# A change to a kernel

A Trainium2 kernel in raw Bass. Each change is traced through the code before it is run; then its result is given, and at the end why.

## The inputs

From the reference program:

~~~python
kernel_name = 'mk_metaformer_d1_conv_nhwc128_74a292'
~~~

The reference program's inputs, by name, type and shape:

~~~text
x: float32 [1, 384, 384, 128]
L0_conv_mask: float32 [1, 384, 384]
L0_conv_ln_g: float32 [128]
L0_conv_ln_b: float32 [128]
L0_conv_Wl: float32 [128, 128]
L0_conv_bl: float32 [128]
L0_conv_Wr: float32 [128, 128]
L0_conv_br: float32 [128]
L0_conv_Wgl: float32 [128, 128]
L0_conv_bgl: float32 [128]
L0_conv_Wgr: float32 [128, 128]
L0_conv_bgr: float32 [128]
L0_conv_cg: float32 [128]
L0_conv_cb: float32 [128]
L0_conv_Wo: float32 [128, 128]
L0_conv_bo: float32 [128]
L0_conv_Wg: float32 [128, 128]
L0_conv_bg: float32 [128]
L0_ffn_gate_w: float32 [64, 128]
L0_ffn_gate_b: float32 [64]
L0_ffn_weight1: float32 [64, 129, 512]
L0_ffn_weight2: float32 [64, 513, 128]
~~~

## The kernel

This version passes the check below. Parts that the changes do not touch are left out, as marked.

~~~python
import concourse.bass as bass
from concourse import mybir
from contextlib import ExitStack
F32 = mybir.dt.float32
F32R = mybir.dt.float32r
U32 = mybir.dt.uint32
ALU = mybir.AluOpType
ACT = mybir.ActivationFunctionType
AX = mybir.AxisListType
N = 384
C = 128
E, H, O, K = 64, 512, 128, 8
P = 128
T = N // P
TOKENS = N * N
HC = H // P
CW = 8
CG = C // CW
IB = 16
NB = N // IB
CONV_EPS1, CONV_EPS2 = 1e-6, 1e-5
LN_EPS = 1e-5
HALF = N // 2
GROUP = 4
# ... lines 25 to 30 left out
def after(eng, sem, count):
    if isinstance(count, int) and count <= 0:
        return
    eng.wait_ge(sem, count)
# ... lines 35 to 41 left out
    def number(self, more=0, each=1):
        return self.q * (self.body * each) + (self.k * each + more)
    def group(self, size, more=0):
        return self.q * (self.body // size) + (self.k // size + more)
    def exists(self):
        return not isinstance(self.q, int) or 0 <= self.number() < self.count
def steps(eng, step, count, body, lead, first=1, more=0):
    for n in range(-lead, first * body):
        step(Step(n // body, n % body, body, count))
    whole = count // body
    with eng.Fori(first, whole - 1) as q:
        for k in range(body):
            step(Step(q, k, body, count))
    for n in range((whole - 1) * body, (whole + 1) * body + more):
        step(Step(n // body, n % body, body, count))
def mk_metaformer(nc, x, mask, ln_g, ln_b, Wl, bl, Wr, br, Wgl, bgl, Wgr, bgr, cg, cb, Wo, bo, Wg, bg,
                  gate_w, gate_b, weight1, weight2, out):
    sides_d = nc.dram_tensor("sides_scratch", [2, CG, T, P, NB, IB * CW], F32).ap()
    prod_d = nc.dram_tensor("product_scratch", [C, N, N], F32).ap()
    xn_d = nc.dram_tensor("normal_scratch", [HALF, P, 2, T, C], F32).ap()
    x_rows = x.rearrange("a i (t p) c -> (a i) p t c", t=T)
    out_rows = out.rearrange("a i (t p) c -> (a i) p t c", t=T)
    out_tokens = out.rearrange("a i j c -> (a i j) c")
    def tensors(stack):
        def sb(name, shape, dt=F32):
            return stack.enter_context(nc.sbuf_tensor(name, shape, dt))
        def pb(name, shape, dt=F32):
            return stack.enter_context(nc.psum_tensor(name, shape, dt))
        def sem(name):
            return stack.enter_context(nc.semaphore(name))
        return sb, pb, sem
    with ExitStack() as keep:
# ... lines 74 to 80 stand in the diff
        with ExitStack() as early:
            sb, _, _ = tensors(early)
            w_hi = sb("w_hi", [C, 4 * C], F32R)
            w_lo = sb("w_lo", [C, 4 * C], F32R)
            mask_T = sb("mask_T", [P, T, N])
            prepare(nc, tensors, ident, w_hi, w_lo, wg_c, wo_c, bo_bc, gate_wT, gate_b2, mask_T,
# ... lines 87 to 102 stand in the diff
    column = "(c o) -> c o"
    with ExitStack() as stack:
        sb, pb, sem = tensors(stack)
# ... lines 106 to 116 left out
        ones = sb("ones", [P, P])
# ... lines 118 to 121 left out
        wop = sb("wop", [C, C])
# ... lines 123 to 125 left out
        ps_o = pb("ps_o", [P, C])
# ... lines 127 to 139 left out
        block = stack.enter_context(nc.Block())
# ... lines 141 to 159 left out
        def _(pool):
            pool.memset(ident[:], 0.0).then_inc(ident_done, 1)
            pool.wait_ge(ident_done, 1)
            pool.affine_select(out=ident[:], in_=ident[:], compare_op=ALU.not_equal, fill=1.0,
                               base=0, pattern=[[-1, P]], channel_multiplier=1).then_inc(ident_done, 1)
        @block.vector
        def _(dve):
# ... lines 167 to 172 left out
            dve.tensor_scalar(cb_wide[:], ones[:], cb_col[:], None, ALU.mult)
            dve.tensor_scalar(wp[:], w_all[:], g_col[:], None, ALU.mult)
            dve.tensor_scalar(wop[:], wo_raw[:], cg_col[:], None, ALU.mult).then_inc(folded, 1)
# ... lines 176 to 182 stand in the diff
            dve.tensor_copy(w_hi[:], wc[:, 0:4 * C]).then_inc(vec, 1)
            dve.wait_ge(vec, 3)
            dve.tensor_tensor(w_lo[:], wc[:, 0:4 * C], w_hi[:].bitcast(F32), ALU.subtract)
# ... lines 186 to 191 left out
        def _(pe):
# ... lines 193 to 254 left out
def half_variance(pool, st, s):
    pool.tensor_tensor(s[:, 1], st[:, :, 1], st[:, :, 4], ALU.subtract)
    pool.tensor_tensor(s[:, 2], st[:, :, 2], st[:, :, 5], ALU.add)
    pool.drain()
    pool.tensor_tensor(s[:, 0], s[:, 1], s[:, 1], ALU.mult)
    pool.tensor_scalar(s[:, 2], s[:, 2], 4.0 / C, 4 * LN_EPS, ALU.mult, ALU.add)
    pool.drain()
    pool.tensor_tensor(s[:, 1], s[:, 2], s[:, 0], ALU.add)
    pool.drain()
def project(nc, tensors, x_rows, sides_d, xn_d, ident, w_hi, w_lo, mask_T):
    U = IB
    AHEAD_STATS, AHEAD_NORM, AHEAD_T, AHEAD_SPLIT = 8, 3, 2, 1
    with ExitStack() as stack:
        sb, pb, sem = tensors(stack)
        xin = sb("xin", [P, U, T * C])
        st = sb("st", [P, U, T, 6])
# ... lines 271 to 275 left out
        gates = sb("gates", [P, 2 * T, 2 * C])
        stage = sb("stage", [P, 2, T, 2, CG, IB // 2, CW, 2])
# ... lines 278 to 291 left out
        gated = sem("p1_gated")
        stored = [sem(f"p1_stored{n}") for n in range(2)]
        block = stack.enter_context(nc.Block())
# ... lines 295 to 302 left out
            def store(b, buf, piece):
                t, side = divmod(piece, 2)
                if piece == 0:
                    sp.wait_ge(gated, (b + 1) * IB * T)
                sp.dma_start(sides_d[side, :, t, :, bass.ds(b, 1), :].rearrange("g p b n -> p g (b n)"),
                             stage[:, buf, t, side].rearrange("p g i c z -> p g (i c z)")).then_inc(stored[buf], 16)
# ... lines 309 to 368 left out
            def step(row):
                if (row + AHEAD_SPLIT).exists():
                    split(row + AHEAD_SPLIT)
                if row.exists():
                    gate(row)
                if (row + AHEAD_STATS).exists():
                    stats(row + AHEAD_STATS)
# ... lines 376 to 395 left out
            def step(row):
                if (row + AHEAD_STATS).exists() and row.k % 2 == 0:
                    scales(row + AHEAD_STATS)
# ... lines 399 to 422 left out
            def step(row):
                if row.exists():
                    projections(row, (0,))
                if (row + AHEAD_T).exists():
                    transposes(row + AHEAD_T)
                if row.exists():
                    projections(row, (1, 2))
            steps(pe, step, N, U, AHEAD_T)
        @block.scalar
        def _(act):
# ... lines 433 to 454 left out
            def step(row):
                if (row + AHEAD_SPLIT).exists():
                    upper(row + AHEAD_SPLIT)
                if (row + AHEAD_NORM).exists():
                    normalise(row + AHEAD_NORM)
# ... lines 460 to 483 stand in the diff
        def _(sp):
            def load(g, buf):
                for piece in range(2 * T):
                    side, t = divmod(piece, T)
                    after(sp, lo_done, (g - 1) * (2 * CW) + 2 * piece + 2 * min(piece, 1))
                    sp.dma_start(raw[:, buf, side, t].rearrange("p i c z -> p (i c z)"),
                                 sides_d[side, bass.ds(g, 1), t].rearrange("g p b n -> p (g b n)")
                                 ).then_inc(loaded[buf], 16)
            load(0, 0)
            load(1, 1)
            with sp.Fori(1, CG // 2) as gg:
                for buf in range(2):
                    load(gg * 2 + buf, buf)
# ... lines 497 to 501 left out
        def _(act):
            def upper(ch):
# ... lines 504 to 506 left out
                    after(act, loaded[1], (g + 1) // 2 * (16 * 2 * T))
# ... lines 508 to 520 stand in the diff
                if (ch + 1).exists():
# ... lines 522 to 529 stand in the diff
        @block.vector
        def _(dve):
            def lower(ch):
                for side in range(2):
                    dve.wait_ge(hi_done, ch.number(side + 1, 2))
                    if side == 0:
                        after(dve, summed, ch.number(-RT, RT))
                    dve.tensor_tensor(lo[ch.k % U][:, side].rearrange("p t (i z) -> p (t i) z", z=2), part(ch, side),
# ... lines 538 to 555 stand in the diff
                if not ch.exists():
# ... lines 557 to 564 stand in the diff
                        pe.matmul(ps[k * RT + r][:], hi[k][:, 0, t, at], hi[k][:, 1, t, :],
                                  start=(t == 0), stop=False)
                        pe.matmul(ps[k * RT + r][:], hi[k][:, 0, t, at], lo[k][:, 1, t, :],
                                  start=False, stop=False)
                        last = pe.matmul(ps[k * RT + r][:], lo[k][:, 0, t, at], hi[k][:, 1, t, :],
# ... lines 570 to 596 stand in the diff
        logits = sb("logits", [P, 2, GT])
        top_v = sb("top_v", [P, 2, K])
        top_i = sb("top_i", [P, 2, K], U32)
# ... lines 600 to 611 stand in the diff
        w1_in = sem("p3_w1")
        xn_in = [sem(f"p3_xn_in{n}") for n in range(XN)]
        scales_done = sem("p3_scales")
# ... lines 615 to 621 stand in the diff
        l_done = sem("p3_l")
        xcp_done = sem("p3_xcp")
# ... lines 624 to 630 stand in the diff
        exp_done = sem("p3_exp")
# ... lines 632 to 634 left out
        block = stack.enter_context(nc.Block())
        def slot(step):
            return step.k // BATCH % 2
# ... lines 638 to 656 stand in the diff
            def store(pair):
                k = pair.k
                sp.wait_ge(x1_done, pair.number(2, 2))
                sp.dma_start(out_pairs[bass.ds(pair.number(), 1)].rearrange("n p h t c -> p (n h t) c"),
                             x1[:, k].rearrange("p h (t c) -> p (h t) c", t=T)).then_inc(stored[k], 16)
            def load_normal(pair):
                after(sp, xT_done, pair.number(2 - 2 * XN, 2))
                sp.dma_start(xn[:, pair.k % XN].rearrange("p h t c -> p (h t c)"),
                             xn_d[bass.ds(pair.number(), 1)].rearrange("n p h t c -> p (n h t c)")
                             ).then_inc(xn_in[pair.k % XN], 16)
            def step(pair):
                if (pair + LOAD_XN).exists():
                    load_normal(pair + LOAD_XN)
                if (pair + LOAD).exists():
# ... lines 671 to 678 stand in the diff
                        sp.dma_start(w1_a[:, g], first_layer(weight1, g)).then_inc(w1_in, 16)
            steps(sp, step, HALF, U, LOAD, first=2)
            sp.wait_ge(w1_in, 16 * (GR // 2))
            for k in range(U):
# ... lines 683 to 696 stand in the diff
                pool.wait_ge(scales_done, seen.group(BATCH, 3))
                after(pool, x1T_done, pair.number(2 - 2 * X1N, 2))
                at = slice(columns(seen, 1, 0).start, columns(seen, 1, 1).stop)
                pool.tensor_tensor(x1n[:, pair.k % X1N].rearrange("p h t c -> p (h t) c"),
                                   x1[:, pair.k].rearrange("p h (t c) -> p (h t) c", c=C),
                                   small[:, slot(seen), 3, at].rearrange("p (n o) -> p n o", o=1)
                                   .broadcast_to([P, 2 * T, C]), ALU.mult).then_inc(x1n_done, 1)
# ... lines 704 to 718 stand in the diff
                better_root(pool, s[:, 3], s[:, 1], s[:, 0], s[:, 2]).then_inc(scales_done, 1)
                pool.drain()
            def keep_found(pair):
                g, place = pair.group(GROUP), pair.k // GROUP
                pool.wait_ge(top_found, pair.group(GROUP, 1))
                pool.tensor_copy(cand_v[:, bass.ds(g, 1), :].rearrange("p g k -> p (g k)"),
                                 top_v[:, place, :]).then_inc(kept, 1)
                pool.wait_ge(place_done, pair.group(GROUP, 1))
                pool.tensor_copy(cand_i[:, bass.ds(g, 1), :].rearrange("p g k -> p (g k)"),
                                 top_i[:, place, :]).then_inc(kept, 1)
            def step(pair):
                if (pair - ADD).exists():
                    for h in range(2):
                        residual(pair - ADD, h)
                if (pair - NORM1).exists():
                    x1_normalise(pair - NORM1)
                ended = pair - EXPS
                if ended.exists() and ended.k % GROUP == GROUP - 1:
                    keep_found(ended)
                first = pair - pair.k % BATCH
                if isinstance(pair.q, int) and pair.number() >= HALF + RECORD:
                    if pair.number() < HALF + RECORD + 2:
                        (variances, scales)[pair.number() - (HALF + RECORD)](pair)
                elif pair.k % BATCH < 2 and ((first - 1 + PRODUCT).exists() or (first - (RECORD + BATCH)).exists()):
                    (variances, scales)[pair.k % BATCH](pair)
            steps(pool, step, HALF, U, PRODUCT, first=2, more=8)
        @block.tensor
        def _(pe):
            def tokens(pair, h):
                pe.wait_ge(xn_in[pair.k % XN], pair.group(XN, 1) * 16)
                after(pe, xcp_done, pair.number(h, 2))
# ... lines 750 to 762 stand in the diff
                for t in range(T):
                    last = pe.matmul(ps_g[:, t * C:(t + 1) * C], xnT[pair.k % 2 * 2 + h][:, t * P:(t + 1) * P], wg_c[:],
# ... lines 765 to 773 stand in the diff
# ... lines 774 to 778 left out
                elif pair.number() == LATE:
                    after(pe, x1cp_done, pair.number(0, 2))
                    if h:
                        pe.wait_ge(xcp_done, 2 * HALF)
# ... lines 783 to 794 left out
# ... lines 795 to 809 stand in the diff
            def tokens(pair, h):
                act.wait_ge(xT_done, pair.number(h + 1, 2))
                after(act, g_done, pair.number(h - 3, 2))
                act.activation(xnT[pair.k % 2 * 2 + h][:], ps_x[:], ACT.Copy).then_inc(xcp_done, 1)
            def gate(pair, h):
# ... lines 815 to 820 stand in the diff
                bank = ps_x if late(pair) and h else ps_t
                act.activation(x1T[pair.k % 2 * 2 + h][:], bank[:], ACT.Copy).then_inc(x1cp_done, 1)
            def expert_logits(pair):
                unit, place = pair.k % GROUP, pair.k // GROUP
# ... lines 825 to 828 left out
                act.activation(logits[:, place, unit * N:(unit + 1) * N], ps_l[:],
                               ACT.Identity, bias=gate_b2[:]).then_inc(log_done, 1)
            def exponentials(pair):
                g, place = pair.group(GROUP), pair.k // GROUP
                act.wait_ge(neg_done, pair.group(GROUP, 1))
                act.wait_ge(place_done, pair.group(GROUP, 1))
                act.activation(logits[:, place, :], logits[:, place, :], ACT.Exp, bias=neg_max[:, place:place + 1],
                               accum_out=exp_sum[:, bass.ds(g, 1)]).then_inc(exp_done, 1)
# ... lines 837 to 843 stand in the diff
                    expert_logits(pair - LOGITS)
# ... lines 845 to 851 stand in the diff
            dve.wait_ge(st_set, 1)
# ... lines 853 to 881 stand in the diff
                dve.wait_ge(log_done, pair.number(1))
                after(dve, exp_done, pair.group(GROUP, -1))
                after(dve, kept, pair.group(GROUP, -1) * 2)
                dve.memset(neg_max[:, place:place + 1], 0.0)
                dve.max(top_v[:, place, :], logits[:, place, :]).then_inc(top_found, 1)
                dve.wait_ge(top_found, pair.group(GROUP, 1))
                dve.tensor_scalar(neg_max[:, place:place + 1], top_v[:, place, 0:1], -1.0, None,
                                  ALU.mult).then_inc(neg_done, 1)
            def places(pair):
# ... lines 891 to 913 stand in the diff
    SW = E // NW
    AHEAD2 = 2
    NC2 = 2 * NG * K
    with ExitStack() as stack:
        sb, pb, sem = tensors(stack)
# ... lines 919 to 924 left out
        place = sb("place", [E, NC2])
# ... lines 926 to 929 left out
        first = sb("first", [E, K])
        found = sb("found", [E, K])
        later = sb("later", [E, K])
        idx = sb("idx", [E, K])
# ... lines 934 to 938 left out
        topv = sb("topv", [E, K])
        xg = sb("xg", [E, K, C])
        xgn = sb("xgn", [E, K, C])
        junk = xgn[:].rearrange("e k c -> e (k c)")[:, 0:NC2]
        st = sb("st4", [E, K, 6])
        mean_var = sb("mean_var", [E, K, 2])
        half = sb("half4", [E, K])
# ... lines 946 to 962 stand in the diff
# ... lines 963 to 965 left out
        ps_p = pb("ps4_p", [C, E])
# ... lines 967 to 969 left out
        ps_oe = pb("ps4_oe", [E, O])
        ps_i = pb("ps4_i", [E, K * E])
        ps_r = [pb(f"ps4_r{n}", [E, 4 * C]) for n in range(2)]
# ... lines 973 to 976 left out
        pool_s = sem("p4_pool")
# ... lines 978 to 987 left out
        pT_s = sem("p4_pT")
# ... lines 989 to 1000 left out
        ibc_s = sem("p4_ibc")
        sel_s = sem("p4_sel")
# ... lines 1003 to 1006 left out
        block = stack.enter_context(nc.Block())
# ... lines 1008 to 1010 left out
        def _(sp):
# ... lines 1012 to 1022 left out
            for g in range(GR // 2):
                sp.dma_start(w1_b[:, g], first_layer(weight1, GR // 2 + g)).then_inc(w1_in[g], 16)
# ... lines 1025 to 1029 left out
        @block.gpsimd
        def _(pool):
# ... lines 1032 to 1040 stand in the diff
            pool.memset(b1[:], 0.0)
# ... lines 1042 to 1059 left out
        def _(dve):
            count = [0]
            def link(ins):
                count[0] += 1
                ins.then_inc(v, 1)
                dve.wait_ge(v, count[0])
# ... lines 1066 to 1104 left out
            dve.tensor_scalar(var_e[:], mean_var[:, :, 1], LN_EPS, None, ALU.add).then_inc(var_s, 1)
            dve.wait_ge(rstd_s, 1)
            link(dve.scalar_tensor_tensor(nbias[:], mean_var[:, :, 0], -1.0, rstd[:], ALU.mult, ALU.mult))
            for k in range(K):
                last = dve.tensor_scalar(xgn[:, k, :], xg[:, k, :], rstd[:, k:k + 1], nbias[:, k:k + 1],
                                         ALU.mult, ALU.add)
# ... lines 1111 to 1119 stand in the diff
            ins.then_inc(pooled_s, 1)
            dve.wait_ge(zeroed, 1)
            dve.wait_ge(pT_s, 1)
            for w in range(NW):
                last = dve.tensor_copy(spread[:, 0, w * SW::NW * SW + 1], ps_p[:, w::NW])
# ... lines 1125 to 1141 stand in the diff
            dve.wait_ge(l1_s, GR)
            dve.wait_ge(b_in, 32 * NW)
            dve.tensor_tensor(h_pre[:], ps_h[:], b1[:], ALU.add).then_inc(pre_s, 1)
# ... lines 1145 to 1148 left out
            last.then_inc(hTc_s, 1)
# ... lines 1150 to 1156 stand in the diff
                                         xg[:, 4 * n:4 * n + 4, :], ALU.add)
            last.then_inc(final_s, 1)
        @block.scalar
        def _(act):
            act.wait_ge(max_s, 1)
            act.activation(eg[:], mv[:].rearrange("e h g k -> e (h g) k")[:, :, 0], ACT.Exp,
                           bias=negm[:]).then_inc(exp_s, 1)
            act.activation(topv[:], v8[:], ACT.Exp, bias=negm[:]).then_inc(exp_s, 1)
            act.wait_ge(pre_s, 1)
            act.activation(h_pre[:], h_pre[:], ACT.Gelu).then_inc(gelu_s, 1)
        @block.tensor
# ... lines 1168 to 1174 stand in the diff
                pe.matmul(ps_h[rows, :], spread[:, 1, 0:EW], spread[:, 1, 0:H], start=True, stop=False)
            for w in range(NW):
# ... lines 1177 to 1183 stand in the diff
                    pe.wait_ge(w1_in[g - GR // 2], 16)
                w1 = places1[g]
                for x in range(EG):
                    e = g * EG + x
                    rows = slice(e % NW * EW, e % NW * EW + SW)
# ... lines 1189 to 1196 left out
            for g in range(GR):
                pe.wait_ge(w2_in[g], 16)
                for f in range(g * EG, (g + 1) * EG, NW):
                    for c in range(HC):
                        for e in range(f, f + NW):
                            w2 = places2[g][:, e % EG].rearrange("p (c o) -> p c o", c=HC)
                            rows = slice(e % NW * EW, e % NW * EW + SW)
# ... lines 1204 to 1207 left out
            pe.wait_ge(zeroed, 1)
# ... lines 1209 to 1215 stand in the diff
        'L0_conv_br', 'L0_conv_Wgl', 'L0_conv_bgl', 'L0_conv_Wgr', 'L0_conv_bgr', 'L0_conv_cg', 'L0_conv_cb',
# ... lines 1217 to 1236 left out
~~~

## The check

Each version is built for the chip and then run in the instruction-level simulator with its race detector on. The run must end, and the outputs must be finite and agree with the reference within bounds. A version can fail by a data race, a semaphore race, a deadlock, NaN or inf, wrong values, a read of memory that it has not written, or a refusal by the build. The simulator fills memory that was never written with NaN and refuses most reads of bytes that still belong to an earlier tile.

## Change 1, to the kernel above

~~~diff
--- before.py
+++ after.py
@@ -74,7 +74,7 @@
         sb, _, _ = tensors(keep)
         ident = sb("ident", [P, P])
         wg_c = sb("wg_c", [C, C])
-        wo_c = sb("wo_c", [C, C])
+        wo_c = sb("wo_c", [C, C + 1])
         bo_bc = sb("bo_bc", [P, C])
         gate_wT = sb("gate_wT", [C, E])
         gate_b2 = sb("gate_b2", [P, 1])
@@ -87,16 +87,17 @@
                     mask, ln_g, ln_b, (Wl, Wr, Wgl, Wgr, Wg), (bl, br, bgl, bgr, bg), cg, cb, Wo, bo,
                     gate_w, gate_b)
             project(nc, tensors, x_rows, sides_d, xn_d, ident, w_hi, w_lo, mask_T)
-        multiply(nc, tensors, sides_d, prod_d)
         sb, _, _ = tensors(keep)
+        squares_T = sb("squares_T", [P, T, N])
+        multiply(nc, tensors, sides_d, prod_d, ident, squares_T)
         cand_v = sb("cand_v", [P, NG, K])
         cand_i = sb("cand_i", [P, NG, K])
         exp_sum = sb("exp_sum", [P, NG])
         w1_a = sb("w1_a", [P, GR // 2, EG, H])
-        finish_rows(nc, tensors, x_rows, out_rows, prod_d, xn_d, ident, wg_c, wo_c, bo_bc, gate_wT, gate_b2,
+        finish_rows(nc, tensors, x_rows, out_rows, prod_d, xn_d, squares_T, ident, wg_c, wo_c, bo_bc, gate_wT, gate_b2,
                     cand_v, cand_i, exp_sum, w1_a, weight1)
-        experts(nc, tensors, out_tokens, ident, cand_v, cand_i, exp_sum, w1_a, weight1,
-                weight2)
+        experts(nc, tensors, out_tokens, ident, cand_v, cand_i, exp_sum, w1_a, squares_T,
+                weight1, weight2)
 def prepare(nc, tensors, ident, w_hi, w_lo, wg_c, wo_c, bo_bc, gate_wT, gate_b2, mask_T,
             mask, ln_g, ln_b, weights, biases, cg, cb, Wo, bo, gate_w, gate_b):
     NW = 5 * C
@@ -176,7 +177,8 @@
             dve.wait_ge(pe_done, 1)
             dve.scalar_tensor_tensor(wc[:, 0:4 * C], ps_a[:], 1.0 / C, wp[:, 0:4 * C], ALU.mult, ALU.add)
             dve.scalar_tensor_tensor(wg_c[:], ps_b[:], 1.0 / C, wp[:, 4 * C:], ALU.mult, ALU.add)
-            dve.scalar_tensor_tensor(wo_c[:], ps_o[:], 1.0 / C, wop[:], ALU.mult, ALU.add)
+            dve.memset(wo_c[:, C:C + 1], 2.0 / C)
+            dve.scalar_tensor_tensor(wo_c[:, 0:C], ps_o[:], 1.0 / C, wop[:], ALU.mult, ALU.add)
             dve.tensor_scalar(bo_bc[:], ps_bo[:], 0.5, None, ALU.mult)
             dve.tensor_scalar(gw_T[:], ps_g[:], 2.0, None, ALU.mult).then_inc(vec, 1)
             dve.wait_ge(vec, 2)
@@ -460,24 +462,31 @@
                 if row.exists():
                     sigmoids(row)
             steps(act, step, N, U, AHEAD_NORM)
-def multiply(nc, tensors, sides_d, prod_d):
+def multiply(nc, tensors, sides_d, prod_d, ident, squares_T):
     RT = N // P
     U = 2
-    DEEP = 3
-    BODY = U * DEEP
+    DEEP = 2
+    BODY = 4
     with ExitStack() as stack:
         sb, pb, sem = tensors(stack)
         raw = sb("raw", [P, 2, 2, T, N // 2, CW, 2])
         hi = [sb(f"hi{n}", [P, 2, T, N], F32R) for n in range(U)]
         lo = [sb(f"lo{n}", [P, 2, T, N], F32R) for n in range(U)]
         prod = sb("prod", [P, DEEP, RT, N])
+        pivot = squares_T
+        square = sb("square", [P, RT, N])
+        squares = sb("squares", [P, RT, N])
         ps = [pb(f"ps_p{n}", [P, N]) for n in range(U * RT)]
         loaded = [sem(f"p2_loaded{n}") for n in range(2)]
         hi_done = sem("p2_hi")
         lo_done = sem("p2_lo")
         summed = sem("p2_summed")
-        copied_a = sem("p2_copied_a")
-        copied_v = sem("p2_copied_v")
+        pivot_set = sem("p2_pivot")
+        copied = sem("p2_copied")
+        squared = sem("p2_squared")
+        cleared = sem("p2_cleared")
+        added = sem("p2_added")
+        turned = sem("p2_turned")
         stored = [sem(f"p2_stored{n}") for n in range(DEEP)]
         block = stack.enter_context(nc.Block())
         @block.sync
@@ -508,13 +517,11 @@
                 after(act, summed, ch.number(-RT, RT))
                 for side in range(2):
                     act.activation(hi[ch.k % U][:, side].rearrange("p t (i z) -> p (t i) z", z=2), part(ch, side), ACT.Copy).then_inc(hi_done, 1)
-            def copy(ch):
-                act.wait_ge(summed, ch.number(1, RT))
-                after(act, stored[ch.k % DEEP], ch.group(DEEP) * 16)
-                act.activation(prod[:, ch.k % DEEP, 0, :], ps[ch.k % U * RT][:], ACT.Copy).then_inc(copied_a, 1)
+            def squares_of(ch):
+                after(act, added, ch.number())
+                act.activation(square[:], prod[:, ch.k % DEEP], ACT.Square).then_inc(squared, 1)
             def store(ch):
-                act.wait_ge(copied_a, ch.number(1))
-                act.wait_ge(copied_v, ch.number(1))
+                act.wait_ge(copied, ch.number(1))
                 act.dma_start(prod_d[bass.ds(ch.number(), 1)].rearrange("c (r p) j -> p (c r) j", p=P),
                               prod[:, ch.k % DEEP]).then_inc(stored[ch.k % DEEP], 16)
             def step(ch):
@@ -522,8 +529,7 @@
                     upper(ch + 1)
                 if (ch - 1).exists():
                     store(ch - 1)
-                if ch.exists():
-                    copy(ch)
+                    squares_of(ch - 1)
             steps(act, step, C, BODY, 1, first=2)
             for n in range(DEEP):
                 act.wait_ge(stored[n], 16 * len(range(n, C, DEEP)))
@@ -538,18 +544,38 @@
                                       hi[ch.k % U][:, side].bitcast(F32).rearrange("p t (i z) -> p (t i) z", z=2),
                                       ALU.subtract).then_inc(lo_done, 1)
             def copy(ch):
-                for r in range(1, RT):
+                for r in range(RT):
                     dve.wait_ge(summed, ch.number(r + 1, RT))
-                    if r == 1:
+                    if isinstance(ch.q, int) and ch.number() == 0:
+                        dve.tensor_copy(pivot[:, r, :], ps[r][:]).then_inc(pivot_set, 1)
+                        dve.wait_ge(pivot_set, r + 1)
+                    if r == 0:
                         after(dve, stored[ch.k % DEEP], ch.group(DEEP) * 16)
-                    last = dve.tensor_copy(prod[:, ch.k % DEEP, r, :], ps[ch.k % U * RT + r][:])
-                last.then_inc(copied_v, 1)
+                        after(dve, squared, ch.number(1 - DEEP))
+                    last = dve.tensor_tensor(prod[:, ch.k % DEEP, r, :], ps[ch.k % U * RT + r][:], pivot[:, r, :],
+                                             ALU.subtract)
+                last.then_inc(copied, 1)
             def step(ch):
                 if (ch + 1).exists():
                     lower(ch + 1)
                 if ch.exists():
                     copy(ch)
             steps(dve, step, C, BODY, 1, first=2)
+            for r in range(RT):
+                dve.wait_ge(turned, r + 1)
+                dve.tensor_scalar(squares_T[:, :, r * P:(r + 1) * P], ps[r][:].rearrange("p (t i) -> p t i", t=T),
+                                  4.0 / C, 4 * LN_EPS, ALU.mult, ALU.add)
+        @block.gpsimd
+        def _(pool):
+            pool.memset(squares[:], 0.0).then_inc(cleared, 1)
+            pool.wait_ge(cleared, 1)
+            def step(ch):
+                if not ch.exists():
+                    return
+                pool.wait_ge(squared, ch.number(1))
+                pool.tensor_tensor(squares[:], squares[:], square[:], ALU.add).then_inc(added, 1)
+                pool.drain()
+            steps(pool, step, C, BODY, 0, first=2)
         @block.tensor
         def _(pe):
             def step(ch):
@@ -557,8 +583,7 @@
                     return
                 k = ch.k % U
                 pe.wait_ge(lo_done, ch.number(2, 2))
-                after(pe, copied_a, ch.number(1 - U))
-                after(pe, copied_v, ch.number(1 - U))
+                after(pe, copied, ch.number(1 - U))
                 for r in range(RT):
                     at = slice(r * P, (r + 1) * P)
                     for t in range(T):
@@ -570,27 +595,38 @@
                                          start=False, stop=(t == T - 1))
                     last.then_inc(summed, 1)
             steps(pe, step, C, BODY, 0, first=2)
-def finish_rows(nc, tensors, x_rows, out_rows, prod_d, xn_d, ident, wg_c, wo_c, bo_bc, gate_wT, gate_b2,
+            pe.wait_ge(copied, C)
+            pe.wait_ge(added, C)
+            for r in range(RT):
+                for t in range(T):
+                    last = pe.transpose(ps[r][:, t * P:(t + 1) * P], squares[:, r, t * P:(t + 1) * P], ident[:])
+                last.then_inc(turned, 1)
+def finish_rows(nc, tensors, x_rows, out_rows, prod_d, xn_d, squares_T, ident, wg_c, wo_c, bo_bc, gate_wT, gate_b2,
                 cand_v, cand_i, exp_sum, w1_a, weight1):
     U = 2 * GROUP
-    LOAD, PRODUCT, LOAD_X, TURN, WEIGH = 8, 7, 4, 2, 1
+    LOAD, PRODUCT, LOAD_X, TURN, WEIGH = 8, 7, 1, 2, 1
     ADD, RECORD, NORM1, TURN1, LOGITS, SEARCH, PLACES, EXPS = 1, 2, 8, 10, 11, 12, 13, 14
     BATCH = 4
-    XN, LOAD_XN = 4, 5
+    XN, LOAD_XN = 4, 4
+    STORE = 2
     X1N = 4
+    PR = 2
+    XR = 4
+    CY = C + 1
     x_pairs = x_rows.rearrange("(n h) p t c -> n p h t c", h=2)
     out_pairs = out_rows.rearrange("(n h) p t c -> n p h t c", h=2)
     prod_pairs = prod_d.rearrange("c (n h) j -> n c h j", h=2)
     with ExitStack() as stack:
         sb, pb, sem = tensors(stack)
-        prodT = [sb(f"prodT{n}", [C, 2, N]) for n in range(U)]
-        xin = sb("x3", [P, U, 2, T * C])
+        prodT = [sb(f"prodT{n}", [C, 2, N]) for n in range(PR)]
+        y_all = sb("y3", [P, U, 2, T * CY])
+        xin = sb("x3", [P, XR, 2, T * C])
         xn = sb("xn3", [P, XN, 2, T, C])
         xnT = [sb(f"xnT{n}", [C, N]) for n in range(4)]
         gates = sb("gates3", [P, 2, 2, T * C])
         branch = sb("branch", [P, 2, 2, T * C])
         x1 = sb("x1", [P, U, 2, T * C])
-        st = sb("st3", [P, 2, 2, BATCH, 2, T, 6])
+        st = sb("st3", [P, 2, BATCH, 2, T, 6])
         small = sb("small3", [P, 2, 4, 2 * BATCH * 2 * T])
         x1n = sb("x1n", [P, X1N, 2, T, C])
         x1T = [sb(f"x1T{n}", [C, N]) for n in range(4)]
@@ -600,12 +636,11 @@
         neg_max = sb("neg_max", [P, 2])
         ps_x = pb("ps3_x", [C, N])
         ps_g = pb("ps3_g", [P, N])
-        ps_o = [pb(f"ps3_o{n}", [P, N]) for n in range(2)]
-        ps_y = [pb(f"ps3_y{n}", [P, N]) for n in range(2)]
+        ps_y = [pb(f"ps3_y{n}", [P, T * CY]) for n in range(4)]
         ps_t = pb("ps3_t", [C, N])
         ps_l = pb("ps3_l", [P, N])
-        prod_in = [sem(f"p3_prod_in{n}") for n in range(U)]
-        x_in = [sem(f"p3_x_in{n}") for n in range(U)]
+        prod_in = [sem(f"p3_prod_in{n}") for n in range(PR)]
+        x_in = [sem(f"p3_x_in{n}") for n in range(XR)]
         stored = [sem(f"p3_stored{n}") for n in range(U)]
         kept = sem("p3_kept")
         st_set = sem("p3_st")
@@ -615,7 +650,6 @@
         x1_done = sem("p3_x1")
         x1n_done = sem("p3_x1n")
         xT_done = sem("p3_xT")
-        oT_done = sem("p3_oT")
         g_done = sem("p3_g")
         y_done = sem("p3_y")
         x1T_done = sem("p3_x1T")
@@ -624,7 +658,8 @@
         gate_done = sem("p3_gate")
         x1cp_done = sem("p3_x1cp")
         log_done = sem("p3_log")
-        o_stats = sem("p3_ostats")
+        y_kept = sem("p3_ykept")
+        one_set = sem("p3_one")
         x1_stats = sem("p3_x1stats")
         bias_done = sem("p3_bias")
         gated = sem("p3_gated")
@@ -638,19 +673,21 @@
         LATE = HALF - TURN - TURN1
         def late(pair):
             return isinstance(pair.q, int) and pair.number() >= LATE
+        def held(pair):
+            return (pair.k + 1) % U
         def columns(step, kind, h):
             at = ((kind * BATCH + step.k % BATCH) * 2 + h) * T
             return slice(at, at + T)
         @block.sync
         def _(sp):
             def load(pair):
-                k = pair.k
-                after(sp, y_done, pair.number(2 - 2 * U, 2))
+                k = pair.k % PR
+                after(sp, y_done, pair.number(2 - 2 * PR, 2))
                 sp.dma_start(prodT[k][:], prod_pairs[bass.ds(pair.number(), 1)].rearrange("n c h j -> c (n h) j")
                              ).then_inc(prod_in[k], 16)
             def load_x(pair):
-                k = pair.k
-                after(sp, x1_done, pair.number(2 - 2 * U, 2))
+                k = pair.k % XR
+                after(sp, x1_done, pair.number(2 - 2 * XR, 2))
                 sp.dma_start(xin[:, k].rearrange("p h (t c) -> p (h t) c", t=T),
                              x_pairs[bass.ds(pair.number(), 1)].rearrange("n p h t c -> p (n h t) c")
                              ).then_inc(x_in[k], 16)
@@ -671,8 +708,8 @@
                     load(pair + LOAD)
                 if (pair + LOAD_X).exists():
                     load_x(pair + LOAD_X)
-                if (pair - ADD).exists():
-                    store(pair - ADD)
+                if (pair - STORE).exists():
+                    store(pair - STORE)
                 if isinstance(pair.q, int) and HALF - 8 <= pair.number() < HALF - 8 + GR:
                     g, odd = divmod(pair.number() - (HALF - 8), 2)
                     if not odd:
@@ -683,14 +720,16 @@
                 sp.wait_ge(stored[k], 16 * (HALF // U))
         @block.gpsimd
         def _(pool):
+            ones_set = [0]
+            pool.wait_ge(st_set, 1)
             def residual(pair, h):
                 k = pair.k
                 pool.wait_ge(gated, pair.number(h + 1, 2))
                 if h == 0:
-                    pool.wait_ge(x_in[k], pair.group(U, 1) * 16)
+                    pool.wait_ge(x_in[k % XR], pair.group(XR, 1) * 16)
                     after(pool, stored[k], pair.group(U) * 16)
                     after(pool, x1n_done, pair.number(1 - U))
-                pool.tensor_tensor(x1[:, k, h, :], branch[:, k % 2, h, :], xin[:, k, h, :],
+                pool.tensor_tensor(x1[:, k, h, :], branch[:, k % 2, h, :], xin[:, k % XR, h, :],
                                    ALU.add).then_inc(x1_done, 1)
             def x1_normalise(pair):
                 seen = pair + RECORD
@@ -704,15 +743,37 @@
             def variances(step):
                 last = step - 1
                 if (last + PRODUCT).exists():
-                    pool.wait_ge(o_stats, (last + PRODUCT).number(2, 2))
+                    pool.wait_ge(y_kept, (last + PRODUCT).number(2, 2))
                 elif (last + (PRODUCT + 1 - BATCH)).exists():
-                    pool.wait_ge(o_stats, 2 * HALF)
+                    pool.wait_ge(y_kept, 2 * HALF)
                 if (last - RECORD).exists():
                     pool.wait_ge(x1_stats, (last - RECORD).number(2, 2))
                 elif (last - (RECORD + BATCH - 1)).exists():
                     pool.wait_ge(x1_stats, 2 * HALF)
                 s = small[:, slot(last)]
-                half_variance(pool, st[:, slot(last)].rearrange("p a u h t s -> p (a u h t) s"), s)
+                half = BATCH * 2 * T
+                half_variance(pool, st[:, slot(last)].rearrange("p u h t s -> p (u h t) s"), s[:, :, half:2 * half])
+                newest = last + PRODUCT
+                oldest = newest - (BATCH - 1)
+                skip, some = 0, BATCH
+                if isinstance(step.q, int):
+                    skip = min(max(0, -oldest.number()), BATCH)
+                    some = min(max(0, HALF - oldest.number()), BATCH)
+                    if some - skip < BATCH:
+                        pool.memset(s[:, 1, 0:half], 1.0).then_inc(one_set, 1)
+                        ones_set[0] += 1
+                        pool.wait_ge(one_set, ones_set[0])
+                if some > skip:
+                    rows = 2 * (some - skip)
+                    first = held(oldest) + skip
+                    means = y_all[:, first:first + some - skip].rearrange("p u h (t c) -> p (u h t) c", t=T)[:, :, C]
+                    at = slice(skip * 2 * T, some * 2 * T)
+                    pool.tensor_tensor(s[:, 0, at], means, means, ALU.mult)
+                    pool.drain()
+                    pool.tensor_tensor(s[:, 1, at].rearrange("p (r t) -> p r t", t=T),
+                                       squares_T[:, :, bass.ds((oldest + skip).number(0, 2), rows)].rearrange("p t r -> p r t"),
+                                       s[:, 0, at].rearrange("p (r t) -> p r t", t=T), ALU.subtract)
+                    pool.drain()
                 first_root(pool, s[:, 3], s[:, 1], s[:, 0])
             def scales(step):
                 s = small[:, slot(step - 2)]
@@ -750,13 +811,6 @@
                 for t in range(T):
                     last = pe.transpose(ps_x[:, t * P:(t + 1) * P], xn[:, pair.k % XN, h, t, :], ident[:])
                 last.then_inc(xT_done, 1)
-            def product(pair, h):
-                if h == 0:
-                    pe.wait_ge(prod_in[pair.k], pair.group(U, 1) * 16)
-                after(pe, o_stats, pair.number(h - 1, 2))
-                for t in range(T):
-                    last = pe.transpose(ps_o[h][:, t * C:(t + 1) * C], prodT[pair.k][:, h, t * P:(t + 1) * P], ident[:])
-                last.then_inc(oT_done, 1)
             def gate(pair, h):
                 pe.wait_ge(xcp_done, pair.number(h + 1, 2))
                 after(pe, gate_done, pair.number(h, 2))
@@ -765,9 +819,12 @@
                                      start=True, stop=True)
                 last.then_inc(g_done, 1)
             def outward(pair, h):
-                after(pe, gated, pair.number(h - 1, 2))
+                if h == 0:
+                    pe.wait_ge(prod_in[pair.k % PR], pair.group(PR, 1) * 16)
+                after(pe, y_kept, pair.number(h - 3, 2))
                 for t in range(T):
-                    last = pe.matmul(ps_y[h][:, t * C:(t + 1) * C], prodT[pair.k][:, h, t * P:(t + 1) * P], wo_c[:],
+                    last = pe.matmul(ps_y[pair.k % 2 * 2 + h][:, t * CY:(t + 1) * CY],
+                                     prodT[pair.k % PR][:, h, t * P:(t + 1) * P], wo_c[:],
                                      start=True, stop=True)
                 last.then_inc(y_done, 1)
             def tokens1(pair, h):
@@ -795,15 +852,12 @@
             def step(pair):
                 turn, weigh, back = pair + TURN, pair + WEIGH, pair - TURN1
                 for h in range(2):
-                    for stage, at in ((gate, weigh), (tokens, turn), (product, pair + PRODUCT),
+                    for stage, at in ((gate, weigh), (tokens, turn), (outward, pair + PRODUCT),
                                       (tokens1, back)):
                         if at.exists():
                             stage(at, h)
                     if h == 0 and (pair - LOGITS).exists():
                         expert_logits(pair - LOGITS)
-                if weigh.exists():
-                    for h in range(2):
-                        outward(weigh, h)
             steps(pe, step, HALF, U, PRODUCT, first=2, more=8)
         @block.scalar
         def _(act):
@@ -815,6 +869,10 @@
                 act.wait_ge(g_done, pair.number(h + 1, 2))
                 after(act, gated, pair.number(h - 3, 2))
                 act.activation(gates[:, pair.k % 2, h, :], ps_g[:], ACT.Tanh, scale=0.5).then_inc(gate_done, 1)
+            def keep_outward(pair, h):
+                act.wait_ge(y_done, pair.number(h + 1, 2))
+                after(act, gated, pair.number(h + 1 - 2 * U, 2))
+                act.activation(y_all[:, held(pair), h, :], ps_y[pair.k % 2 * 2 + h][:], ACT.Copy).then_inc(y_kept, 1)
             def tokens1(pair, h):
                 act.wait_ge(x1T_done, pair.number(h + 1, 2))
                 after(act, l_done, pair.number(-1))
@@ -837,7 +895,7 @@
             def step(pair):
                 turn, weigh, back = pair + TURN, pair + WEIGH, pair - TURN1
                 for h in range(2):
-                    for stage, at in ((gate, weigh), (tokens, turn), (tokens1, back)):
+                    for stage, at in ((gate, weigh), (tokens, turn), (keep_outward, pair + PRODUCT), (tokens1, back)):
                         if at.exists():
                             stage(at, h)
                 if (pair - LOGITS).exists():
@@ -845,7 +903,7 @@
                 ended = pair - EXPS
                 if ended.exists() and ended.k % GROUP == GROUP - 1:
                     exponentials(ended)
-            steps(act, step, HALF, U, TURN, first=2, more=8)
+            steps(act, step, HALF, U, PRODUCT, first=2, more=8)
         @block.vector
         def _(dve):
             dve.memset(st[:], 0.0).then_inc(st_set, 1)
@@ -853,29 +911,26 @@
             def x1_records(pair, h):
                 dve.wait_ge(x1_done, pair.number(h + 1, 2))
                 for t in range(T):
-                    last = dve.bn_stats(st[:, slot(pair + RECORD), 1, (pair + RECORD).k % BATCH, h, t, :], x1[:, pair.k, h, t * C:(t + 1) * C])
+                    last = dve.bn_stats(st[:, slot(pair + RECORD), (pair + RECORD).k % BATCH, h, t, :], x1[:, pair.k, h, t * C:(t + 1) * C])
                 last.then_inc(x1_stats, 1)
-            def product_records(pair, h):
-                dve.wait_ge(oT_done, pair.number(h + 1, 2))
-                for t in range(T):
-                    last = dve.bn_stats(st[:, slot(pair - PRODUCT), 0, (pair - PRODUCT).k % BATCH, h, t, :], ps_o[h][:, t * C:(t + 1) * C])
-                last.then_inc(o_stats, 1)
             def bias(pair, h):
                 seen = pair - PRODUCT
                 s = small[:, slot(seen), 3, columns(seen, 0, h)]
-                dve.wait_ge(y_done, pair.number(h + 1, 2))
+                dve.wait_ge(y_kept, pair.number(h + 1, 2))
                 if h == 0:
                     dve.wait_ge(scales_done, seen.group(BATCH, 3))
-                y = ps_y[h]
+                y = y_all[:, held(pair), h]
                 for t in range(T):
-                    last = dve.scalar_tensor_tensor(y[:, t * C:(t + 1) * C], y[:, t * C:(t + 1) * C],
+                    last = dve.scalar_tensor_tensor(y[:, t * CY:t * CY + C], y[:, t * CY:t * CY + C],
                                                     s[:, t:t + 1], bo_bc[:], ALU.mult, ALU.add)
                 last.then_inc(bias_done, 1)
             def apply_gate(pair, h):
                 dve.wait_ge(gate_done, pair.number(h + 1, 2))
                 dve.wait_ge(bias_done, pair.number(h + 1, 2))
                 after(dve, x1_done, pair.number(h - 3, 2))
-                dve.scalar_tensor_tensor(branch[:, pair.k % 2, h, :], gates[:, pair.k % 2, h, :], 1.0, ps_y[h][:],
+                dve.scalar_tensor_tensor(branch[:, pair.k % 2, h, :].rearrange("p (t c) -> p t c", t=T),
+                                         gates[:, pair.k % 2, h, :].rearrange("p (t c) -> p t c", t=T), 1.0,
+                                         y_all[:, held(pair), h].rearrange("p (t c) -> p t c", t=T)[:, :, 0:C],
                                          ALU.add, ALU.mult).then_inc(gated, 1)
             def largest(pair):
                 place = pair.k // GROUP
@@ -891,23 +946,20 @@
                 place = pair.k // GROUP
                 dve.max_index(top_i[:, place, :], top_v[:, place, :], logits[:, place, :]).then_inc(place_done, 1)
             def step(pair):
-                if (pair + PRODUCT).exists() or (pair - RECORD).exists():
+                if (pair - RECORD).exists():
                     after(dve, scales_done, pair.group(BATCH, 1))
                 for stage, at in ((bias, pair), (apply_gate, pair), (x1_records, pair - RECORD)):
                     if at.exists():
                         for h in range(2):
                             stage(at, h)
-                if (pair + PRODUCT).exists():
-                    for h in range(2):
-                        product_records(pair + PRODUCT, h)
                 ended = pair - SEARCH
                 if ended.exists() and ended.k % GROUP == GROUP - 1:
                     largest(ended)
                 ended = pair - PLACES
                 if ended.exists() and ended.k % GROUP == GROUP - 1:
                     places(ended)
-            steps(dve, step, HALF, U, PRODUCT, first=2, more=8)
-def experts(nc, tensors, out_tokens, ident, cand_v, cand_i, exp_sum, w1_a, weight1,
+            steps(dve, step, HALF, U, 0, first=2, more=8)
+def experts(nc, tensors, out_tokens, ident, cand_v, cand_i, exp_sum, w1_a, squares_T, weight1,
             weight2):
     EW = 32
     NW = P // EW
@@ -946,17 +998,17 @@
         var_e = sb("var_e", [E, K])
         rstd = sb("rstd", [E, K])
         nbias = sb("nbias", [E, K])
-        pooled = sb("pooled", [E, C])
+        spare = squares_T[0:E].rearrange("e t n -> e (t n)")
+        pooled = spare[:, K * E + O + 2 * E:K * E + O + 2 * E + C]
         b1 = sb("b1", [P, H])
         b2 = sb("b2", [P, O])
         h_pre = b1
         out_w = b2
         spot = sb("spot", [P, E])
-        out_e = sb("out_e", [E, O])
+        out_e = spare[:, K * E:K * E + O]
         diag = place[:, 0:K * E].rearrange("e (k a) -> e k a", k=K)
-        idx_bc = sb("idx_bc", [E, K, E])
-        ones = sb("ones4", [E, E])
-        lower = sb("lower", [E, E])
+        idx_bc = spare[:, 0:K * E].rearrange("e (k a) -> e k a", k=K)
+        lower, ones = (spare[:, at:at + E] for at in (K * E + O, K * E + O + E))
         sel = [old[:].rearrange("e h g k -> e (h g k)")[:, 0:K * E].rearrange("e (k a) -> e k a", k=K)
                for old in (mv, mi)]
         sel_t = diag
@@ -1032,9 +1084,9 @@
             pool.iota(place[:], pattern=[[1, NC2]], base=0, channel_multiplier=0,
                       allow_small_or_imprecise_dtypes=True).then_inc(placed, 1)
             pool.memset(half[:], -0.5)
-            pool.memset(ones[:], 1.0).then_inc(pool_s, 1)
+            pool.memset(ones, 1.0).then_inc(pool_s, 1)
             pool.wait_ge(pool_s, 1)
-            pool.affine_select(out=lower[:], in_=ones[:], compare_op=ALU.is_gt, fill=0.0, base=0,
+            pool.affine_select(out=lower, in_=ones, compare_op=ALU.is_gt, fill=0.0, base=0,
                                pattern=[[-1, E]], channel_multiplier=1).then_inc(pool_s, 1)
             pool.tensor_copy(spot[:].rearrange("p (a w) -> p a w", w=NW),
                              ident[:].rearrange("p (w a) -> p a w", w=NW)[:, 0:E // NW, :])
@@ -1111,9 +1163,9 @@
             link(last)
             for k in range(K):
                 if k == 0:
-                    ins = dve.tensor_scalar(pooled[:], xgn[:, k, :], topv[:, k:k + 1], None, ALU.mult)
+                    ins = dve.tensor_scalar(pooled, xgn[:, k, :], topv[:, k:k + 1], None, ALU.mult)
                 else:
-                    ins = dve.scalar_tensor_tensor(pooled[:], xgn[:, k, :], topv[:, k:k + 1], pooled[:],
+                    ins = dve.scalar_tensor_tensor(pooled, xgn[:, k, :], topv[:, k:k + 1], pooled,
                                                    ALU.mult, ALU.add)
                 if k < K - 1:
                     link(ins)
@@ -1125,17 +1177,17 @@
             last.then_inc(pTc_s, 1)
             dve.wait_ge(ibc_s, 1)
             dve.wait_ge(pool_s, 2)
-            link(dve.tensor_copy(idx_bc[:], ps_i[:].rearrange("e (k a) -> e k a", k=K)))
+            link(dve.tensor_copy(idx_bc, ps_i[:].rearrange("e (k a) -> e k a", k=K)))
             for k in range(K):
                 if k == 0:
-                    link(dve.tensor_scalar(sel[0], idx_bc[:], idx[:, k:k + 1], topv[:, k:k + 1],
+                    link(dve.tensor_scalar(sel[0], idx_bc, idx[:, k:k + 1], topv[:, k:k + 1],
                                            ALU.is_equal, ALU.mult))
                 else:
-                    link(dve.tensor_scalar(sel_t, idx_bc[:], idx[:, k:k + 1], topv[:, k:k + 1],
+                    link(dve.tensor_scalar(sel_t, idx_bc, idx[:, k:k + 1], topv[:, k:k + 1],
                                            ALU.is_equal, ALU.mult))
                     link(dve.tensor_tensor(sel[k % 2], sel[(k - 1) % 2], sel_t, ALU.add))
             for k in range(K):
-                link(dve.scalar_tensor_tensor(junk[:, 0:E], idx_bc[:, k, :], idx[:, k:k + 1], lower[:],
+                link(dve.scalar_tensor_tensor(junk[:, 0:E], idx_bc[:, k, :], idx[:, k:k + 1], lower,
                                               ALU.is_equal, ALU.mult, accum_out=dup[:, k:k + 1]))
             link(dve.scalar_tensor_tensor(idx_s[:], dup[:], float(TOKENS), idx[:], ALU.mult, ALU.add))
             dve.tensor_copy(idx_su[:], idx_s[:]).then_inc(scat_i, 1)
@@ -1150,7 +1202,7 @@
             dve.wait_ge(l2_s, 1)
             dve.tensor_tensor(out_w[:], ps_ow[:], b2[:], ALU.add).then_inc(wide_s, 1)
             dve.wait_ge(order_s, 1)
-            dve.tensor_copy(out_e[:], ps_oe[:]).then_inc(sel_s, 1)
+            dve.tensor_copy(out_e, ps_oe[:]).then_inc(sel_s, 1)
             dve.wait_ge(add_s, 1)
             for n in range(2):
                 last = dve.tensor_tensor(xgn[:, 4 * n:4 * n + 4, :], ps_r[n][:].rearrange("e (k c) -> e k c", k=4),
@@ -1168,7 +1220,7 @@
         def _(pe):
             pe.wait_ge(pool_s, 2)
             pe.wait_ge(diag_s, 1)
-            pe.matmul(ps_i[:], ones[:], place[:, 0:K * E], start=True, stop=True).then_inc(ibc_s, 1)
+            pe.matmul(ps_i[:], ones, place[:, 0:K * E], start=True, stop=True).then_inc(ibc_s, 1)
             pe.wait_ge(zeroed, 1)
             for w in range(NW):
                 rows = slice(w * EW, (w + 1) * EW)
@@ -1177,7 +1229,7 @@
                 rows = slice(w * EW, (w + 1) * EW)
                 pe.matmul(ps_ow[rows, :], spread[:, 1, 0:EW], spread[:, 1, 0:O], start=True, stop=False)
             pe.wait_ge(pooled_s, 1)
-            pe.transpose(ps_p[:], pooled[:], ident[0:E, 0:E]).then_inc(pT_s, 1)
+            pe.transpose(ps_p[:], pooled, ident[0:E, 0:E]).then_inc(pT_s, 1)
             pe.wait_ge(pTc_s, 1)
             for g in range(GR):
                 if g >= GR // 2:
@@ -1209,7 +1261,7 @@
             pe.matmul(ps_oe[:], spot[:], out_w[:], start=True, stop=True).then_inc(order_s, 1)
             pe.wait_ge(sel_s, 1)
             for k in range(K):
-                last = pe.matmul(ps_r[k // 4][:, k % 4 * C:(k % 4 + 1) * C], sel[(K - 1) % 2][:, k, :], out_e[:],
+                last = pe.matmul(ps_r[k // 4][:, k % 4 * C:(k % 4 + 1) * C], sel[(K - 1) % 2][:, k, :], out_e,
                                  start=True, stop=True)
             last.then_inc(add_s, 1)
 _INS = ['x', 'L0_conv_mask', 'L0_conv_ln_g', 'L0_conv_ln_b', 'L0_conv_Wl', 'L0_conv_bl', 'L0_conv_Wr',
~~~

### Trace

1. The hunks in order.
 - `wo_c` becomes [C, C+1]. `squares_T` [P, T, N] joins `keep` before `multiply` and is passed on to the later stages.
 - `prepare`: column C of `wo_c` is set to 2/C.
 - `multiply`: DEEP 3→2 and BODY 6→4; a pivot, `square` and `squares`; semaphores `pivot_set`, `copied`, `squared`, `cleared`, `added`, `turned`; DVE does all copies; a Pool stream is added; PE transposes at the end.
 - `finish_rows`: `prodT` 8→2, `xin` 8→4, `y_all` of 8 slots, four `ps_y`; `ps_o`, `oT_done` and `o_stats` go; `st` loses a dimension; LOAD_X 4→1, LOAD_XN 5→4, STORE 2; outward runs 7 pairs ahead; the variance comes from `squares_T`.
 - `experts`: five tensors become slices of `squares_T`.

2. Arithmetic. The stored product is `ps - pivot`, where the pivot is channel 0. Does the shift change the result? Channel layer norm ignores a constant per token, and `wo_c[:, 0:C]` is built as `ps_o/C + wop`, the form of a folded centring. Column C gives 2·mean. `squares_T` is 4/C·Σd² + 4·LN_EPS. Subtracting `means*means` leaves 4·var + 4·eps, the same quantity as `half_variance` makes. The scale agrees.

3. Pivot and `squares_T` share bytes. Channel 0 writes `pivot[:, r, :]` and waits `pivot_set >= r + 1` before reading it. The last pivot read precedes `copied` = 128. PE waits `copied >= C` and `added >= C`, and DVE waits `turned >= r + 1` before overwriting. Row r goes to columns r*P onward, with t outer, so element [j%P, t, i] holds token (i, j). PE writes bank r+1 while DVE reads bank r, so the banks differ.

4. `prod` slots. Channel 5 in slot 1 needs channel 3 stored and squared: group is 2, giving 32 on `stored[1]`, and `number(1 - DEEP)` = 4, which counts squares 0..3. ACT squares channel n-1 in step n, behind `copied >= n` from `store`. The new call sits inside `if (ch - 1).exists()`, so channel -1 is never squared. The tail runs to n=131 and covers 127.

5. `square` is one buffer. ACT waits `added >= ch` and Pool waits `squared >= ch+1`. The accumulator's in-place add is followed by `pool.drain()`, and its memset is waited through `cleared`. Cycle? DVE copy(n) needs square(n-2), which ACT does in step n-1 after upper(n); that needs sums only through n-2. No cycle.

6. BODY=4. U and DEEP both divide 4, and 128/4=32 is whole. Lines 504-506 of `upper` are left out. The old body 6 did not divide 8 channels per group, so the group number already could not be fixed by k.

7. `multiply` space in bytes: raw 147456, hi and lo 36864, prod 9216, square and squares 9216, squares_T 4608, other kept tensors 2312. The sum is 209672 against about 208 KiB (the Trainium skill's SBUF page: 224 KiB less 16 KiB scratch). It fits.

8. `finish_rows` space: prodT 6144, y_all 24768, xin 12288, xn 12288, xnT 6144, gates and branch 12288, x1 24576, st 1152, small 1536, x1n 12288, x1T 6144, logits with GT taken as 1536 12288, small remainder 136: 132040. Kept: 2312 + 4608 + 3264 + 65536 for half of weight1. The total is about 207760, less than the same sum before. PSUM is `ps_x`, `ps_g`, four `ps_y`, `ps_t`, `ps_l`: eight banks, and 387 fp32 is 1548 bytes, inside one bank.

9. `y_all` slots. At Pool step -4, `last`=-5, newest=2, oldest=-1, skip=1, held(oldest)=0, so slots 1..3 hold pairs 0..2 and columns 6..24 are used. At step 0 oldest=3 gives slots 4..7; at 4, oldest=7 gives slot 0. At 188, oldest=191, some=1, rows=2, columns 382..383, in bounds. At 192, some=0, so only the memset acts. In the Fori the last such step is 180, oldest 183, full batch. `ones_set` counts only in unrolled parts, so its values stay right.

10. Is `s[:, 2, 0:24]` read unwritten? Only the upper half is now written by `half_variance`, and `better_root` receives `s[:, 2]`. Its body is left out. Formerly that row held a variance partial with no meaning to a root and `s[:, 1]` carries the value, so it serves as scratch written first. The same holds for the unused `s[:, 0, 0:6]` at step -4. Row 1 is filled by the waited memset.

11. Waits removed with `product_records`. Pool formerly saw `st` set through `o_stats`; now `pool.wait_ge(st_set, 1)` stands first. Batch b has scale count b+3, and DVE waits `group(BATCH, 1)` = b+1 before rewriting its `st` slot, which covers batch b-2. Bias(0) has seen=-7, group 1, met by the scales at step -3.

12. Overwrites. `keep_outward(p,h)` waits gated ≥ 2p+h-15, so pair p-8 is gated, and that gate follows the scales which follow Pool's read of the means. `ps_y` waits `y_kept` ≥ 2p+h-3, the previous user of the bank. `prodT` waits `y_done` ≥ 2p-2. `xin` waits `x1_done` ≥ 2p-6.

13. Cycle among engines? SP step n needs y(n+6) from PE step n-1, xT(n) from PE step n-2, and x1(n-2) from Pool step n-1. Pool variances at n need y_kept(n+6), from ACT step n-1, which needs gated(n-2). Bias(n+3) needs scales of step n+1. ACT step n needs gated(n-1), whose scales came at step n-3 or earlier. Each dependence points backward.

14. `experts`: idx_bc 0..512, out_e 512..640, lower 640..704, ones 704..768, pooled 768..896, all inside 1152 and disjoint. Each is written before its read under existing waits. Net growth is about 1 KiB; the whole sum cannot be formed.

15. Weighing. The riskiest new access is Pool's read of the mean column beside ACT's slot reuse, and `after(act, gated, pair.number(h + 1 - 2 * U, 2))` closes it. What remains is unseen: the root helpers and the `experts` total. The forecast is a pass.

Verdict before the run: it passes the check (chance of passing: 80 in 100).

### Result

The version passed the check.

## Why change 1 passed

A near version failed with a data race:

~~~text
RaceCondition: Single-core race (core 0)
READ(st3) without proper synchronization with prior op WRITE(st3) which is DVE instruction #3355, but this READ is only synchronized with DVE instructions through #3354.
Prior Instruction I-10122 : DVE Memset out=[dt.float32@st3_set:[[288, 128], [1, 288]]] mode=Const constant=0  update:S[p3_st]++1
Current Instruction I-6717 :  PL TensorTensor wait:S[p3_ykept]>=6 out=[dt.float32@small3_set+72:[[384, 128], [1, 24]]] in=[dt.float32@st3_set+1:[[288, 128], [6, 24]], dt.float32@st3_set+4:[[288, 128], [6, 24]]] op=AluOpType.subtract 
~~~

From that version to this one:

~~~diff
--- before.py
+++ after.py
@@ -722,4 +722,5 @@
         def _(pool):
             ones_set = [0]
+            pool.wait_ge(st_set, 1)
             def residual(pair, h):
                 k = pair.k
~~~

The version holds because the Pool stream opens with `pool.wait_ge(st_set, 1)`, directly after `ones_set = [0]`. The first `variances` call is at step -4: `last` is -5 and `newest` is 2. It waits `y_kept >= 6`, and no `x1_stats` wait applies yet. `half_variance` then reads `st` slot 0, whose only writer so far is `dve.memset(st[:], 0.0).then_inc(st_set, 1)`.

Before the change the wait was on `o_stats`, which DVE raised in `product_records` after its own `dve.wait_ge(st_set, 1)`, so Pool inherited the memset. Now `y_kept` is raised by ACT, behind `y_done` from PE and `prod_in` from a DMA. At that point the chain holds no DVE work of this block.

The near version differs only by the missing wait. Its message names the pair: DVE Memset I-10122 on `st3`, and Pool TensorTensor I-6717 with `wait:S[p3_ykept]>=6`, output `small3_set+72` (row 1, columns 24 to 47 of slot 0), input `st3_set+1`. Pool is synchronised with DVE only through #3354, and the memset is #3355.

The deciding rule, from the code and the message, is that a cross-engine read needs a wait reaching its writer. The Trainium skill's architecture overview likewise says that engines synchronise only through semaphores.

On a chip. No chip run of this version is shown, and a pass in the simulator leaves that open.

The trace in hindsight. Step 11 decided it: it named the removed `product_records`, the order Pool had inherited through `o_stats`, and the `st_set` wait that replaces it. The space sums, slot numbers and wait counts agree with the printed code on recount. Step 15 ranked the mean-column reuse of `y_all` as riskiest; its line does hold, but the near run broke at the access of step 11. Step 6 rested on the left-out lines 504-506. Step 10 guessed at `better_root`, whose body is left out. The pass settles for the simulator that neither broke the check, and that `experts` fits.

To carry over. When a change moves a wait from a semaphore raised by one engine to one raised by another, list what the old wait also ordered, such as an initial memset on the first engine, and find a new wait for each first read.
